# Banded one-hot matmuls in the edge-to-visit setup, and a new split of the final scale and offset work between the vector and GpSimd engines

A Trainium2 kernel in raw Bass, reviewed for correctness before it was run.

## The reference

~~~python
import numpy as np
import jax
import jax.numpy as jnp
def _softmax(x, axis=-1):
    return jax.nn.softmax(x, axis=axis)
def _gelu(x):
    return jax.nn.gelu(x, approximate=True)
def _silu(x):
    return jax.nn.silu(x)
def _sigmoid(x):
    return jax.nn.sigmoid(x)
def _layernorm(x, axis=-1, eps=1e-05):
    m = jnp.mean(x, axis=axis, keepdims=True)
    v = jnp.var(x, axis=axis, keepdims=True)
    return (x - m) / jnp.sqrt(v + eps)
def _scatter_add(tgt, idx, src, axis=0):
    return tgt.at[idx].add(src)
def _segment_sum(src, seg, n):
    return jax.ops.segment_sum(src, seg, n)
kernel_name = 'mk_gnn_resnorm_d2_gnn_r8_8d16bc'
def setup_inputs(seed: int=0):
    np.random.seed(seed)
    _w = jnp.asarray
    def _rec_inputs():
        import jax
        import jax.numpy as jnp
        _gk = jax.random.key(seed)
        x = -0.0006008 + 1.001 * jax.random.normal(jax.random.fold_in(_gk, 1), (6250, 256), jnp.float32)
        src = jax.random.randint(jax.random.fold_in(_gk, 2), (100000,), 0, 6250, jnp.int32)
        dst = jax.random.randint(jax.random.fold_in(_gk, 3), (100000,), 0, 6250, jnp.int32)
        _o = jnp.argsort(dst, stable=True)
        src = src[_o]
        dst = dst[_o]
        edge_type_8 = jax.random.randint(jax.random.fold_in(_gk, 13), (100000,), 0, 8, jnp.int32)
        return (x, src, dst, edge_type_8)
    x, src, dst, edge_type_8 = _rec_inputs()
    def _L0_gnn_setup():
        import jax, jax.numpy as jnp
        import numpy as np
        N_NODES = 1250
        N_EDGES = 40000
        D = 256
        def _mean_aggregate(x, src, dst, n_nodes):
            msg = x[src]
            summed = jax.ops.segment_sum(msg, dst, num_segments=n_nodes)
            deg = jax.ops.segment_sum(jnp.ones((src.shape[0],), x.dtype), dst, num_segments=n_nodes)
            return summed / jnp.maximum(deg, 1.0)[:, None]
        def _sage_conv(x, src, dst, Wl, bl, Wr, n_nodes):
            mean_nb = _mean_aggregate(x, src, dst, n_nodes)
            return mean_nb @ Wl.T + bl + x @ Wr.T
        key = jax.random.key(seed)
        ks = jax.random.split(key, 9)
        x = jax.random.normal(ks[0], (N_NODES, D), dtype=jnp.float32)
        edge_index = jax.random.randint(ks[1], (2, N_EDGES), 0, N_NODES, dtype=jnp.int32)
        s = 1.0 / np.sqrt(D)
        W1l = jax.random.uniform(ks[2], (D, D), jnp.float32, -s, s)
        b1l = jax.random.uniform(ks[3], (D,), jnp.float32, -s, s)
        W1r = jax.random.uniform(ks[4], (D, D), jnp.float32, -s, s)
        W2l = jax.random.uniform(ks[5], (D, D), jnp.float32, -s, s)
        b2l = jax.random.uniform(ks[6], (D,), jnp.float32, -s, s)
        W2r = jax.random.uniform(ks[7], (D, D), jnp.float32, -s, s)
        return {'x': x, 'edge_index': edge_index, 'W1l': W1l, 'b1l': b1l, 'W1r': W1r, 'W2l': W2l, 'b2l': b2l, 'W2r': W2r}
    _L0_gnn_all = _L0_gnn_setup()
    _L0_gnn_in = {k: v for k, v in _L0_gnn_all.items() if k in ('W1l', 'b1l', 'W1r', 'W2l', 'b2l', 'W2r')}
    del _L0_gnn_all
    def _L1_gnn_setup():
        import jax, jax.numpy as jnp
        import numpy as np
        N_NODES = 2500
        N_EDGES = 40000
        NUM_RELS = 8
        DIM = 256
        BN_EPS = 1e-05
        key = jax.random.key(seed)
        k1, k2, k3, k4, k5 = jax.random.split(key, 5)
        h = jax.random.normal(k1, (N_NODES, DIM), dtype=jnp.float32)
        weight = jax.random.normal(k2, (NUM_RELS, DIM, DIM), dtype=jnp.float32) * 0.05
        gamma = jnp.ones((DIM,), dtype=jnp.float32)
        beta = jnp.zeros((DIM,), dtype=jnp.float32)
        src = jax.random.randint(k3, (N_EDGES,), 0, N_NODES, dtype=jnp.int32)
        dst = jax.random.randint(k4, (N_EDGES,), 0, N_NODES, dtype=jnp.int32)
        rel = jax.random.randint(k5, (N_EDGES,), 0, NUM_RELS, dtype=jnp.int32)
        return {'h': h, 'weight': weight, 'gamma': gamma, 'beta': beta, 'src': src, 'dst': dst, 'rel': rel}
    _L1_gnn_all = _L1_gnn_setup()
    _L1_gnn_in = {k: v for k, v in _L1_gnn_all.items() if k in ('weight', 'gamma', 'beta')}
    del _L1_gnn_all
    return {'x': x, 'src': src, 'dst': dst, 'edge_type_8': edge_type_8, 'L0_gnn_W1l': _L0_gnn_in['W1l'], 'L0_gnn_b1l': _L0_gnn_in['b1l'], 'L0_gnn_W1r': _L0_gnn_in['W1r'], 'L0_gnn_W2l': _L0_gnn_in['W2l'], 'L0_gnn_b2l': _L0_gnn_in['b2l'], 'L0_gnn_W2r': _L0_gnn_in['W2r'], 'L1_gnn_weight': _L1_gnn_in['weight'], 'L1_gnn_gamma': _L1_gnn_in['gamma'], 'L1_gnn_beta': _L1_gnn_in['beta']}
def reference(x, src, dst, edge_type_8, L0_gnn_W1l, L0_gnn_b1l, L0_gnn_W1r, L0_gnn_W2l, L0_gnn_b2l, L0_gnn_W2r, L1_gnn_weight, L1_gnn_gamma, L1_gnn_beta):
    import jax
    import jax.numpy as jnp
    def _L0_gnn_ref(x, edge_index, W1l, b1l, W1r, W2l, b2l, W2r):
        import jax, jax.numpy as jnp
        import numpy as np
        N_NODES = 1250
        N_EDGES = 40000
        D = 256
        def _mean_aggregate(x, src, dst, n_nodes):
            msg = x[src]
            summed = jax.ops.segment_sum(msg, dst, num_segments=n_nodes)
            deg = jax.ops.segment_sum(jnp.ones((src.shape[0],), x.dtype), dst, num_segments=n_nodes)
            return summed / jnp.maximum(deg, 1.0)[:, None]
        def _sage_conv(x, src, dst, Wl, bl, Wr, n_nodes):
            mean_nb = _mean_aggregate(x, src, dst, n_nodes)
            return mean_nb @ Wl.T + bl + x @ Wr.T
        src, dst = (edge_index[0], edge_index[1])
        n = x.shape[0]
        h = jax.nn.relu(_sage_conv(x, src, dst, W1l, b1l, W1r, n))
        h = jax.nn.relu(_sage_conv(h, src, dst, W2l, b2l, W2r, n))
        out = _sage_conv(h, src, dst, W2l, b2l, W2r, n)
        return out
    def _L1_gnn_ref(h, weight, gamma, beta, src, dst, rel):
        import jax, jax.numpy as jnp
        import numpy as np
        N_NODES = 2500
        N_EDGES = 40000
        NUM_RELS = 8
        DIM = 256
        BN_EPS = 1e-05
        all_h = jnp.einsum('ni,rio->nro', h, weight)
        msg = all_h[src, rel]
        agg = jax.ops.segment_sum(msg, dst, num_segments=h.shape[0])
        mean = jnp.mean(agg, axis=0)
        var = jnp.mean(jnp.square(agg - mean), axis=0)
        out = (agg - mean) * jax.lax.rsqrt(var + BN_EPS) * gamma + beta
        return out
    edge_index = jnp.stack([src, dst])
    x = _layernorm(x + _L0_gnn_ref(x, edge_index, L0_gnn_W1l, L0_gnn_b1l, L0_gnn_W1r, L0_gnn_W2l, L0_gnn_b2l, L0_gnn_W2r), axis=-1)
    x = _layernorm(x + _L1_gnn_ref(x, L1_gnn_weight, L1_gnn_gamma, L1_gnn_beta, src, dst, edge_type_8), axis=-1)
    return x
_drawn_inputs = setup_inputs
def setup_inputs(seed=0):
    import zlib
    import numpy as np
    out = dict(_drawn_inputs(seed))
    spreads = {'L1_gnn_gamma': (1.0, 0.2), 'L1_gnn_beta': (0.0, 0.1)}
    factors = {'L0_gnn_b1l': 6.967}
    for name, (base, spread) in spreads.items():
        noise = np.random.default_rng([zlib.crc32(name.encode()), seed]).standard_normal(out[name].shape)
        drawn = base * np.exp(spread * noise) if base else spread * noise
        out[name] = jnp.asarray(drawn.astype(out[name].dtype))
    for name, factor in factors.items():
        out[name] = (out[name] * factor).astype(out[name].dtype)
    return out
~~~

## The kernel before

This version passed the check below.

Parts that the change does not touch are left out, as marked.

~~~python
import numpy as np
import concourse.bass as bass
from concourse import mybir
from contextlib import ExitStack
P = 128
N_NODES = 6250
D = 256
N_EDGES = 100000
RELS = 8
EPS = 1e-5
BLOCKS = -(-N_NODES // P)
LAST_ROWS = N_NODES - (BLOCKS - 1) * P
WHOLE_TILES = N_EDGES // P
LAST_EDGES = N_EDGES - WHOLE_TILES * P
QUAD = 4
RUN = 4
G_SLOTS = QUAD * RUN
RUNS = -(-N_EDGES // (P * G_SLOTS))
QUADS = RUNS * RUN
TILES = QUADS * QUAD
VISITS = QUADS + BLOCKS - 1
CHUNKS = -(-TILES // P)
BOUNDS = BLOCKS + 1
KC = D // P
GROUP = 7
GROUPS = BLOCKS // GROUP
OFFSET_GROUPS = 5
FAR = 1 << 16
CONSTANTS = 14
SAGE = 3
G_WIDTH = D + 16
VT = VISITS * QUAD
HALF = VT // 2
HALF_RELS = RELS // 2
SOURCE_LOTS = ((0, 4), (4, CHUNKS))
assert GROUPS * GROUP == BLOCKS and RUNS % 2 == 1 and HALF <= 512 and QUADS * QUAD * P > N_EDGES
def build_gnn(nc, x, src, dst, rel, W1l, b1l, W1r, W2l, b2l, W2r, Wrel, gamma, beta, out):
    fp32, bf16, i32 = mybir.dt.float32, mybir.dt.bfloat16, mybir.dt.int32
    ALU = mybir.AluOpType
    ACT = mybir.ActivationFunctionType
    ds = bass.ds
    tables = [x] + [nc.dram_tensor(f"node_table_{n}", [BLOCKS * P, D], fp32) for n in range(1, SAGE)]
    rel_table = nc.dram_tensor("node_relation_table", [BLOCKS * P * RELS, D], fp32)
    ctx = ExitStack()
    with ctx:
        def sb(name, shape, dt):
            return ctx.enter_context(nc.sbuf_tensor(name, shape, dt))
        def sem(name):
            return ctx.enter_context(nc.semaphore(name))
        X = sb("X", [P, BLOCKS, D], fp32)
        H = sb("H", [P, BLOCKS, D], fp32)
        G = sb("G", [P, G_SLOTS, G_WIDTH], fp32)
        M = sb("M", [P, 2, QUAD, P], fp32)
        rel_dst = sb("rel_dst", [P, VT], fp32)
        node_idx = sb("node_idx", [P, CHUNKS * P], i32)
        rel_idx = sb("rel_idx", [P, CHUNKS * P], i32)
        run_idx = sb("run_idx", [P, 2, G_SLOTS], i32)
        stage = sb("stage", [P, 2, RELS * D], fp32)
        ident = sb("ident", [P, P], fp32)
        ones = sb("ones", [P, P], fp32)
        zrow = sb("zrow", [1, 2 * D], bf16)
        node_iota = sb("node_iota", [P, P], bf16)
        eps = sb("eps", [P, 1], fp32)
        bounds = sb("bounds", [1, BOUNDS], i32)
# ... lines 65 to 74 left out
        wrel = sb("wrel", [P, KC, RELS * D], fp32)
        stats = sb("stats", [P, GROUP, 6], fp32)
        moments = sb("moments", [P, GROUP, 2], fp32)
        rstd = sb("rstd", [P, GROUP], fp32)
        nbias = sb("nbias", [P, GROUP], fp32)
        gamma_b, beta_b, scale_b, shift = (sb(name, [P, D], fp32)[:, :] for name in ("gamma_b", "beta_b", "scale_b", "shift"))
        square = sb("square", [P, 2, D], fp32)
        flat = H[:, :, :].rearrange("p b d -> p (b d)")
# ... lines 83 to 86 left out
        EC = CHUNKS * P
# ... lines 88 to 108 left out
        banks = ctx.enter_context(nc.psum_tensor("banks", [P, 8, 512], fp32))
        AGG, TURN, LIN, REL = 0, 2, 3, 4
# ... lines 111 to 159 left out
        projected = sem("projected")
        left_taken = sem("left_taken")
        root_kept = sem("root_kept")
        table_out = [sem("table_out0"), sem("table_out1")]
        y_stats = sem("y_stats")
        y_moments = sem("y_moments")
        y_root = sem("y_root")
        y_rstd = sem("y_rstd")
        x1_ready = sem("x1_ready")
        x1_kept = sem("x1_kept")
        x1_turned = sem("x1_turned")
        x1T_ready = sem("x1T_ready")
        rel_done = sem("rel_done")
        low_taken = sem("low_taken")
        high_taken = sem("high_taken")
        rel_out = [sem("rel_out0"), sem("rel_out1")]
        first_copied = sem("first_copied")
        first_summed = sem("first_summed")
        shift_ready = sem("shift_ready")
        sq_ready = sem("sq_ready")
        sums_done = sem("sums_done")
        bn_step = sem("bn_step")
        bn_root = sem("bn_root")
        scale_ready = sem("scale_ready")
        offset_ready = sem("offset_ready")
        offset_added = sem("offset_added")
        offset_added_2 = sem("offset_added_2")
        scaled = sem("scaled")
        z_ready = sem("z_ready")
        z_stats = sem("z_stats")
        z_moments = sem("z_moments")
        z_root = sem("z_root")
        z_rstd = sem("z_rstd")
        norm_ready = sem("norm_ready")
        normed = sem("normed")
        out_done = [sem("out_done0"), sem("out_done1")]
        def wait_apart(eng, semaphore, value):
            if not isinstance(value, int):
                value = eng.to_reg(value)
            eng.wait_ge(made, 1)
            eng.wait_ge(semaphore, value)
        def over_blocks(eng, steps, peel=1):
            deep = max(lag for lag, _ in steps)
            first = deep + peel
            last = first + (BLOCKS - first) // 2 * 2
            def blocks(i, parity, known):
                for lag, step in steps:
                    if not known or 0 <= i - lag < BLOCKS:
                        step(i - lag, (parity - lag) & 1)
            for i in range(first):
                blocks(i, i & 1, True)
            with eng.Fori(first, last - 1, 2) as i:
                blocks(i, first & 1, False)
                blocks(i + 1, (first + 1) & 1, False)
            for i in range(last, BLOCKS + deep):
                blocks(i, i & 1, True)
        def is_first(j):
            return isinstance(j, int) and j == 0
        def ahead(j, k):
            return min(j + k, BLOCKS) if isinstance(j, int) else j + k
        block = ctx.enter_context(nc.Block())
        @block.sync
        def _(sp):
            whole = (CHUNKS - 1) * P * P
            tail = WHOLE_TILES - (CHUNKS - 1) * P
            def load_edges(arr, to, loaded):
                to3 = to.rearrange("p (c e) -> p c e", e=P)
                sp.dma_start(to3[:, 0:CHUNKS - 1, :],
                             arr[0:whole].rearrange("(c t e) -> t c e", t=P, e=P)).then_inc(loaded, 16)
                sp.dma_start(to3[0:tail, CHUNKS - 1, :],
                             arr[whole:whole + tail * P].rearrange("(t e) -> t e", e=P)).then_inc(loaded, 16)
                sp.dma_start(to3[tail:tail + 1, CHUNKS - 1, 0:LAST_EDGES],
                             arr[whole + tail * P:N_EDGES].rearrange("(t e) -> t e", t=1)).then_inc(loaded, 16)
            def load_x(g):
                b0, nb = g * GROUP, GROUP - (g == GROUPS - 1)
                sp.dma_start(X[:, b0:b0 + nb, :], x[b0 * P:(b0 + nb) * P, :].rearrange(
                    "(b p) d -> p b d", p=P)).then_inc(x_in[g], 16)
# ... lines 237 to 249 left out
            def load_norm():
                for to, v in ((gamma_b, gamma), (beta_b, beta)):
                    sp.dma_start(to, v.rearrange("(a d) -> a d", a=1).to_broadcast([P, D])).then_inc(norm_in, 16)
            sp.wait_ge(pads, 3)
            load_edges(src, src_i, src_in)
# ... lines 255 to 261 left out
            for n in range(SAGE + 1):
                idx = node_idx if n < SAGE else rel_idx
                def copy_run(run, parity):
                    half = (parity + n) % 2
                    if n > 0 or not isinstance(run, int) or run >= 2:
                        for k in range(RUN):
                            sp.wait_ge(g_in[k], run * (16 * QUAD) + 16 * QUAD * (n * RUNS - 1))
                    sp.dma_start(run_idx[:, half, :], idx[:, ds(run * G_SLOTS, G_SLOTS)]
                                 ).then_inc(run_copied[half], 16)
                sp.wait_ge(node_idx_ready if n < SAGE else rel_idx_ready, len(SOURCE_LOTS))
                peeled = (max(later) // 2 + 1) * 2 if n == 0 else 2
                for run in range(peeled):
# ... lines 274 to 281 left out
            for g in range(GROUPS):
                b0, nb = g * GROUP, GROUP - (g == GROUPS - 1)
                sp.wait_ge(normed, GROUP * (g + 1))
                sp.dma_start(out[b0 * P:(b0 + nb) * P, :].rearrange("(b p) d -> p b d", p=P),
                             H[:, b0:b0 + nb, :]).then_inc(out_done[g % 2], 16)
            sp.dma_start(out[(BLOCKS - 1) * P:N_NODES, :], H[0:LAST_ROWS, BLOCKS - 1, :]).then_inc(out_done[1], 16)
            sp.wait_ge(out_done[0], 16 * ((GROUPS + 1) // 2))
            sp.wait_ge(out_done[1], 16 * (GROUPS // 2 + 1))
        @block.gpsimd
        def _(pool):
            gp = nc.gpsimd
            for to, v in ((dst_i, FAR), (src_i, 0), (typ_i, 0)):
                gp.memset(to[:, (CHUNKS - 1) * P:], v).then_inc(pads, 1)
            gp.memset(X[:, BLOCKS - 1, :], 0.0).then_inc(xpad, 1)
            gp.memset(ident[:, :], 0.0).then_inc(made, 1)
# ... lines 297 to 299 left out
            def count(to, width, step, base, by_partition):
                gp.iota(to, pattern=[[step, width]], base=base, channel_multiplier=by_partition,
                        allow_small_or_imprecise_dtypes=True).then_inc(made, 1)
            count(thresholds, 64, P, 0, 0)
            gp.iota(fourth_i, pattern=[[0, 1]], base=0, channel_multiplier=1).then_inc(made, 1)
            count(part_iota, 1, 1, 0, 1)
            gp.iota(visit_iota.rearrange("p (w i) -> p w i", i=QUAD), pattern=[[1, VISITS], [0, QUAD]], base=0,
                    channel_multiplier=0, allow_small_or_imprecise_dtypes=True).then_inc(made, 1)
            gp.memset(minus_block, -float(P)).then_inc(made, 1)
            gp.memset(ones_b, 1.0).then_inc(made, 1)
            count(tile_iota, CHUNKS, P, -QUAD, 1)
            count(column_iota, VT, 1, 0, 0)
            count(node_iota[:, :], P, 1, -P, 0)
            gp.memset(ones[:, :], 1.0).then_inc(made, 1)
# ... lines 314 to 316 left out
            for n in range(SAGE + 1):
                idx = node_idx if n < SAGE else rel_idx
                table = tables[n] if n < SAGE else rel_table
                freed = n * (QUADS - 1)
                if 0 < n < SAGE:
                    for parity in range(2):
                        pool.wait_ge(table_out[parity], 16 * n * ((BLOCKS + 1 - parity) // 2))
                elif n == SAGE:
                    for parity in range(2):
                        pool.wait_ge(rel_out[parity], 16 * ((BLOCKS + 1 - parity) // 2))
                def gathers(run, parity, first=False):
                    for s in range(G_SLOTS):
                        k = s // QUAD
                        if s == 0:
                            half = (parity + n) % 2
                            wait_apart(pool, run_copied[half], run * 8 + 8 * (n * RUNS - half + 2))
                        if s % QUAD == 0 and not first:
                            wait_apart(pool, quad_free, run * RUN + (freed + k + 1 - RUN))
                        gp.indirect_dma_start(
                            out=G[:, s, 0:D], out_offset=None, in_=table[:, :],
                            in_offset=bass.IndirectOffsetOnAxis(ap=run_idx[:, half, s:s + 1], axis=0),
                        ).then_inc(g_in[k], 16)
                gathers(0, 0, first=True)
                gathers(1, 1)
                with pool.Fori(2, RUNS - 2, 2) as run:
                    gathers(run, 0)
                    gathers(run + 1, 1)
                gathers(RUNS - 1, 0)
            pool.wait_ge(scale_ready, 1)
            for g in range(GROUPS):
                part = H[:, g * GROUP:(g + 1) * GROUP, :]
                gp.tensor_tensor(part, part, scale_b.unsqueeze(1).to_broadcast([P, GROUP, D]),
                                 ALU.mult).then_inc(scaled, 1)
            pool.wait_ge(offset_ready, 1)
            for g in range(OFFSET_GROUPS, GROUPS):
                part = X[:, g * GROUP:(g + 1) * GROUP, :]
                gp.tensor_tensor(part, part, shift.unsqueeze(1).to_broadcast([P, GROUP, D]),
                                 ALU.add).then_inc(offset_added_2, 1)
        @block.tensor
        def _(pe):
            te = nc.tensor
            pe.wait_ge(ident_ready, 1)
            def turn_sources(arr, ready, turned_):
                pe.wait_ge(ready, 1)
                for k, (c0, c1) in enumerate(SOURCE_LOTS):
                    for c in range(c0, c1):
                        last = te.transpose(banks[:, REL + k, (c - c0) * P:(c - c0 + 1) * P],
                                            arr[:, c * P:(c + 1) * P], ident[:, :])
                    last.then_inc(turned_, 1)
            turn_sources(src_f, src_ready, src_turned)
            pe.wait_ge(below_ready, CHUNKS)
            pe.wait_ge(fourth_ready, 2)
            for c in range(CHUNKS):
                te.matmul(banks[0:BOUNDS, AGG, 0:1], below[:, c * 64:c * 64 + BOUNDS], fourth,
                          start=(c == 0), stop=(c == CHUNKS - 1))
            for c in range(CHUNKS):
                last = te.matmul(banks[0:1, AGG + 1, 0:BOUNDS], fourth, below[:, c * 64:c * 64 + BOUNDS],
                                 start=(c == 0), stop=(c == CHUNKS - 1))
            last.then_inc(counted, 1)
            pe.wait_ge(made, CONSTANTS)
            pe.wait_ge(started_ready, 1)
            for h in range(2):
                last = te.matmul(banks[:, TURN + h, 0:HALF], ones_b[0:BLOCKS, :],
                                 started[0:BLOCKS, h * HALF:(h + 1) * HALF], start=True, stop=True)
            last.then_inc(spread, 1)
            for h in range(2):
                te.matmul(banks[:, AGG + h, 0:HALF], minus_block[0:BLOCKS, :],
                          started[0:BLOCKS, h * HALF:(h + 1) * HALF], start=True, stop=False)
            for c in range(CHUNKS):
                pe.wait_ge(at_tile_ready, c + 1)
                if c == 0:
                    pe.wait_ge(split_ready, 2)
                for h in range(2):
                    for part in (dst_high, dst_low):
                        last = te.matmul(banks[:, AGG + h, 0:HALF], part[:, c * P:(c + 1) * P],
                                         at_tile[c % 2][:, h * HALF:(h + 1) * HALF], start=False,
                                         stop=(c == CHUNKS - 1 and part is dst_low))
                last.then_inc(rel_summed, 1)
            pe.wait_ge(node_idx_ready, len(SOURCE_LOTS))
            turn_sources(typ_f, typ_ready, typ_turned)
            pe.wait_ge(weights_in, 64)
            pe.wait_ge(rel_idx_ready, len(SOURCE_LOTS))
            for n in range(4):
                for k in range(KC):
                    for o in range(KC):
                        last = te.transpose(banks[:, REL + n, (k * KC + o) * P:(k * KC + o + 1) * P],
                                            w_in[n][:, o, k * P:(k + 1) * P], ident[:, :])
                last.then_inc(weights_turned, 1)
            pe.wait_ge(weights_ready, 4)
            pe.wait_ge(biases_in, 32)
            pe.wait_ge(bounds_ready, 1)
            pe.wait_ge(rel_dst_ready, 1)
            pe.sem_inc(m_free, 1)
            for n in range(SAGE + 1):
                before = n * BLOCKS
                wl, wr = (wT[0], wT[1]) if n == 0 else (wT[2], wT[3])
                bias = biases[0:1, min(n, 1), :]
                def visit(run, k, b, parity):
                    pe.wait_ge(m_ready, run * RUN + b + (k + n * VISITS + 1))
                    pe.wait_ge(g_in[k], run * (16 * QUAD) + 16 * QUAD * (n * RUNS + 1))
                    width = D + (n == 0)
                    for i in range(QUAD):
                        last = te.matmul(banks[:, AGG + (parity + before) % 2, 0:width],
                                         M[:, (k + parity + n * VISITS) % 2, i, :], G[:, k * QUAD + i, 0:width],
                                         start=False, stop=False, skip_group_check=True)
                        if i == 0:
                            last.then_inc(m_free, 1)
                    return last
                def visits(b, parity):
                    if n > 0 or not isinstance(b, int) or b >= 2:
                        pe.wait_ge(agg_read, b + (before - 1))
                    te.matmul(banks[:, AGG + (parity + before) % 2, 0:D + (n == 0)], zrow[0:1, 0:P],
                              zrow[0:1, 0:D + (n == 0)], start=True, stop=False, skip_group_check=True)
                    lo = te.value_load(bounds[0:1, ds(b, 1)], min_val=0, max_val=QUADS - 1)
                    hi = te.value_load(bounds[0:1, ds(b + 1, 1)], min_val=0, max_val=QUADS - 1)
                    with pe.Fori(lo >> 2, (hi >> 2) + 1) as run:
                        for k in range(RUN):
                            quad = run * RUN + k
                            with te.If((quad - lo) * (hi - 1 - quad) >= 0):
                                visit(run, k, b, parity).then_inc(quad_free, 1)
                            with te.If(quad == hi):
                                visit(run, k, b, parity).then_inc(agg_done, 1)
                def turn(j, parity):
# ... lines 440 to 444 left out
                    for k in range(KC):
                        last = te.transpose(banks[:, TURN, (KC + k) * P:(KC + k + 1) * P],
                                            h_now[:, k * P:(k + 1) * P], ident[:, :])
                    last.then_inc(turn_done, 1)
                def linear(j, parity):
                    pe.wait_ge(turn_read, j + (before + 1))
# ... lines 451 to 453 left out
                    for k in range(2 * KC):
                        last = te.matmul(banks[:, LIN, 0:D], turned[:, k, :], (wl, wr)[k // KC][:, k % KC, :],
                                         start=False, stop=(k == 2 * KC - 1))
                    last.then_inc(lin_done, 1)
                def turn_h(j, parity):
                    pe.wait_ge(lin_read, j + (before + 1))
                    if not is_first(j):
                        pe.wait_ge(hT_ready, j)
                    for k in range(KC):
                        last = te.transpose(banks[:, REL, k * P:(k + 1) * P], h_next[:, k * P:(k + 1) * P], ident[:, :])
                    last.then_inc(hT_done, 1)
                def project(j, parity):
                    pe.wait_ge(hT_ready, j + 1)
# ... lines 467 to 473 left out
                    for k in range(KC):
                        last = te.matmul(banks[:, REL + 2, 0:D], hT[:, k, :], wT[3][:, k, :],
                                         start=False, stop=(k == KC - 1))
                    last.then_inc(projected, 1)
                def turn_x1(j, parity):
                    pe.wait_ge(x1_ready, j + 1)
# ... lines 480 to 483 left out
                    for k in range(KC):
                        last = te.transpose(banks[:, TURN, k * P:(k + 1) * P], x1_now[:, k * P:(k + 1) * P],
                                            ident[:, :])
                    last.then_inc(x1_turned, 1)
                def relations(j, parity):
                    pe.wait_ge(x1T_ready, j + 1)
                    for q in range(4):
# ... lines 491 to 495 left out
                        if q % 2 == 1:
                            last.then_inc(rel_done, 1)
                def sum_first(j, parity):
                    if isinstance(j, int) and j == 0:
                        pe.wait_ge(first_copied, 1)
                        te.matmul(banks[:, TURN, 0:D], ones[:, :], mean[:, :], start=True,
                                  stop=True).then_inc(first_summed, 1)
                def sums(j, parity):
                    rows = LAST_ROWS if isinstance(j, int) and j == BLOCKS - 1 else P
# ... lines 505 to 508 left out
                    te.matmul(banks[:, LIN, D:2 * D], ones[0:rows, :], square[0:rows, parity, :],
                              start=False, stop=False, skip_group_check=True).then_inc(sums_done, 1)
                if n == 0:
                    over_blocks(pe, [(0, visits), (1, turn), (1, linear)])
# ... lines 513 to 517 left out
                else:
                    pe.wait_ge(lin_read, (SAGE - 1) * BLOCKS)
                    te.matmul(banks[:, LIN, 0:2 * D], zrow[0:1, 0:P], zrow[0:1, :],
                              start=True, stop=False, skip_group_check=True)
                    over_blocks(pe, [(0, visits), (0, sum_first), (1, sums)])
        @block.vector
        def _(dve):
# ... lines 525 to 534 left out
            dve.wait_ge(made, 4)
            ve.tensor_scalar(fourth_i, fourth_i, QUAD - 1, None, ALU.bitwise_and).then_inc(fourth_ready, 1)
            dve.wait_ge(fourth_ready, 1)
            ve.tensor_scalar(fourth, fourth_i, float(QUAD - 1), None, ALU.is_equal).then_inc(fourth_ready, 1)
            dve.wait_ge(dst_ready, 1)
            for c in range(CHUNKS):
                ve.tensor_scalar(below[:, c * 64:(c + 1) * 64], thresholds, dst_f[:, (c + 1) * P - 1:(c + 1) * P],
                                 None, ALU.is_gt).then_inc(below_ready, 1)
            ve.tensor_scalar(dst_low_i, dst_i, 255, None, ALU.bitwise_and).then_inc(low_ready, 1)
            dve.wait_ge(low_ready, 1)
            ve.tensor_copy(dst_low, dst_low_i).then_inc(split_ready, 1)
            dve.wait_ge(split_ready, 1)
            ve.tensor_tensor(dst_high, dst_f, dst_low, ALU.subtract).then_inc(split_ready, 1)
            dve.wait_ge(counted, 1)
            ve.tensor_tensor(first_visit[0:BOUNDS, :], banks[0:BOUNDS, AGG, 0:1], part_iota[0:BOUNDS, :],
                             ALU.add).then_inc(first_ready, 1)
            ve.tensor_copy(bounds[0:1, :], banks[0:1, AGG + 1, 0:BOUNDS]).then_inc(bounds_ready, 1)
            dve.wait_ge(first_ready, 1)
            dve.wait_ge(made, CONSTANTS)
            ve.tensor_scalar(started[0:BLOCKS, :], visit_iota[0:BLOCKS, :], first_visit[0:BLOCKS, :],
                             None, ALU.is_ge).then_inc(started_ready, 1)
            dve.wait_ge(typ_in, 16 * 3)
            ve.scalar_tensor_tensor(out=typ_f, in0=src_i, scalar=float(RELS), in1=typ_i,
                                    op0=ALU.mult, op1=ALU.add).then_inc(typ_ready, 1)
            dve.wait_ge(spread, 1)
            for h in range(2):
                ve.scalar_tensor_tensor(out=tile_of[:, h * HALF:(h + 1) * HALF], in0=banks[:, TURN + h, 0:HALF],
                                        scalar=-float(QUAD), in1=column_iota[:, h * HALF:(h + 1) * HALF],
                                        op0=ALU.mult, op1=ALU.add).then_inc(tile_of_ready, 1)
            dve.wait_ge(tile_of_ready, 2)
            for c in range(CHUNKS):
                if c >= 2:
                    dve.wait_ge(rel_summed, c - 1)
                ve.tensor_scalar(at_tile[c % 2], tile_of, tile_iota[:, c:c + 1], None,
                                 ALU.is_equal).then_inc(at_tile_ready, 1)
            dve.wait_ge(rel_summed, CHUNKS)
            for h in range(2):
                last = ve.tensor_copy(rel_dst[:, h * HALF:(h + 1) * HALF], banks[:, AGG + h, 0:HALF])
            last.then_inc(rel_dst_ready, 1)
            take_sources(typ_turned, rel_idx, rel_idx_ready)
            dve.wait_ge(rel_dst_ready, 1)
            dve.wait_ge(bounds_ready, 1)
            for n in range(SAGE + 1):
                before = n * BLOCKS
                def selections(b, parity):
                    lo = ve.value_load(bounds[0:1, ds(b, 1)], min_val=0, max_val=QUADS - 1)
                    hi = ve.value_load(bounds[0:1, ds(b + 1, 1)], min_val=0, max_val=QUADS - 1)
                    with dve.Fori(lo, hi + 1) as quad:
                        dve.wait_ge(m_free, quad + b + (n * VISITS + 1))
                        ve.tensor_tensor(
                            M[:, (quad + b + n * VISITS) & 1, :, :],
                            node_iota[:, :].unsqueeze(1).to_broadcast([P, QUAD, P]),
                            rel_dst[:, ds((quad + b) * QUAD, QUAD)].unsqueeze(2).to_broadcast([P, QUAD, P]),
                            ALU.is_equal).then_inc(m_ready, 1)
                def degrees(j, parity):
                    dve.wait_ge(agg_done, j + 1)
                    ve.tensor_scalar(rdeg[:, ds(j, 1)], banks[:, AGG + parity, D:D + 1], 1.0, None,
                                     ALU.max).then_inc(deg_clamped, 1)
                    wait_apart(dve, deg_clamped, j + 1)
                    ve.reciprocal(rdeg[:, ds(j, 1)], rdeg[:, ds(j, 1)]).then_inc(deg_ready, 1)
                def keep_root(j, parity):
                    dve.wait_ge(projected, j + 1)
                    ve.tensor_tensor(H[:, j, :], banks[:, REL + 2, 0:D], X[:, j, :], ALU.add).then_inc(root_kept, 1)
                def layernorm(j, parity):
                    dve.wait_ge(agg_done, j + (before + 1))
                    if not isinstance(j, int) or j > 0:
                        dve.wait_ge(x1_turned, j)
                        dve.wait_ge(x1_kept, j)
                    ve.scalar_tensor_tensor(out=x1_now[:, :], in0=banks[:, AGG + (parity + before) % 2, 0:D],
                                            scalar=rdeg[:, ds(j, 1)], in1=H[:, j, :], op0=ALU.mult,
                                            op1=ALU.add).then_inc(agg_read, 1)
                    dve.wait_ge(agg_read, j + (before + 1))
# ... lines 607 to 612 left out
                    ve.tensor_scalar(x1_now[:, :], x1_now[:, :], moments[:, 0, 0:1], rstd[:, 0:1], ALU.subtract,
                                     ALU.mult).then_inc(x1_ready, 1)
                def take_high(j, parity):
                    if not isinstance(j, int) or j >= 2:
# ... lines 617 to 620 left out
                def deviations(j, parity):
                    bank = AGG + (parity + before) % 2
                    dve.wait_ge(agg_done, j + (before + 1))
                    if isinstance(j, int) and j == 0:
                        ve.tensor_copy(mean[:, :], banks[:, bank, 0:D]).then_inc(first_copied, 1)
                        dve.wait_ge(first_summed, 1)
                        ve.tensor_scalar(shift, banks[:, TURN, 0:D], 1.0 / P, None, ALU.mult).then_inc(shift_ready, 1)
                        dve.wait_ge(shift_ready, 1)
                    ve.tensor_tensor(H[:, j, :], banks[:, bank, 0:D], shift, ALU.subtract).then_inc(agg_read, 1)
# ... lines 630 to 633 left out
                elif n == 2:
                    over_blocks(dve, [(0, selections), (2, take_high), (0, layernorm)], peel=2)
                else:
                    over_blocks(dve, [(0, selections), (0, deviations)])
            steps = [0]
# ... lines 639 to 643 left out
            dve.wait_ge(sums_done, BLOCKS)
            then(ve.tensor_scalar(mean[:, 0:D], banks[:, LIN, 0:D], 1.0 / N_NODES, None, ALU.mult))
            then(ve.tensor_tensor(shift, mean[:, 0:D], mean[:, 0:D], ALU.mult))
            then(ve.scalar_tensor_tensor(out=scale_b, in0=banks[:, LIN, D:2 * D], scalar=1.0 / N_NODES,
                                         in1=shift, op0=ALU.mult, op1=ALU.subtract))
            dve.wait_ge(bn_root, 1)
            then(ve.reciprocal(scale_b, scale_b))
            then(ve.tensor_tensor(scale_b, scale_b, gamma_b, ALU.mult))
            ve.tensor_tensor(mean[:, 0:D], mean[:, 0:D], scale_b, ALU.mult).then_inc(scale_ready, 1)
            dve.wait_ge(scale_ready, 1)
            ve.tensor_tensor(shift, beta_b, mean[:, 0:D], ALU.subtract).then_inc(offset_ready, 1)
            dve.wait_ge(offset_ready, 1)
            for g in range(GROUPS + 1):
                b0 = g * GROUP
                xg, zg = (arr[:, min(b0, BLOCKS - GROUP):min(b0 + GROUP, BLOCKS), :] for arr in (X, H))
                if g < OFFSET_GROUPS:
                    ve.tensor_tensor(xg, xg, shift.unsqueeze(1).to_broadcast([P, GROUP, D]),
                                     ALU.add).then_inc(offset_added, 1)
                if g > 0:
                    dve.wait_ge(z_root, g)
                    ve.reciprocal(rstd[:, :], rstd[:, :]).then_inc(z_rstd, 1)
                    dve.wait_ge(z_rstd, g)
                    ve.scalar_tensor_tensor(out=nbias[:, :], in0=moments[:, :, 0], scalar=-1.0, in1=rstd[:, :],
                                            op0=ALU.mult, op1=ALU.mult).then_inc(norm_ready, 1)
                if g == GROUPS:
                    break
                if g < OFFSET_GROUPS:
                    dve.wait_ge(offset_added, g + 1)
                else:
                    dve.wait_ge(offset_added_2, g + 1 - OFFSET_GROUPS)
                dve.wait_ge(scaled, g + 1)
                ve.tensor_tensor(zg, zg, xg, ALU.add).then_inc(z_ready, 1)
                dve.wait_ge(z_ready, g + 1)
                for i in range(GROUP):
                    ve.bn_stats(stats[:, i, :], H[:, b0 + i, :]).then_inc(z_stats, 1)
                dve.wait_ge(z_stats, b0 + GROUP)
                if g > 0:
                    dve.wait_ge(norm_ready, g)
                    dve.wait_ge(normed, b0)
                for i in range(GROUP):
                    ve.bn_aggr(moments[:, i, :], stats[:, i, :]).then_inc(z_moments, 1)
        @block.scalar
        def _(act):
            sc = nc.scalar
            for n in range(4):
                act.wait_ge(weights_turned, n + 1)
                sc.activation(wT[n][:, :, :], banks[:, REL + n, :].rearrange("p (k o) -> p k o", k=KC),
                              ACT.Copy).then_inc(weights_ready, 1)
            for n in range(SAGE + 1):
                before = n * BLOCKS
                def means(j, parity):
                    act.wait_ge(agg_done, j + (before + 1))
                    if n == 0:
                        act.wait_ge(deg_ready, j + 1)
                    if n > 0 or not isinstance(j, int) or j > 0:
                        act.wait_ge(turn_done, j + before)
                    if n == 0 and is_first(j):
                        act.wait_ge(x_in[0], 16)
                    elif n == 0 and isinstance(j, int) and j == GROUP - 1:
                        for g in range(1, GROUPS):
                            act.wait_ge(x_in[g], 16 if g < GROUPS - 1 else 32)
                    sc.activation(h_now[:, :], (X if n == 0 else H)[:, j, :], ACT.Copy)
                    sc.activation(mean[:, :], banks[:, AGG + (parity + before) % 2, 0:D], ACT.Copy,
                                  scale=rdeg[:, ds(j, 1)]).then_inc(agg_read, 1)
                def take_turned(j, parity):
# ... lines 709 to 713 left out
                def hidden(j, parity):
                    wait_apart(act, lin_done, j + (before + 1))
                    if n == 0:
                        sc.activation(H[:, j, :], banks[:, LIN, 0:D], ACT.Relu).then_inc(lin_read, 1)
                    else:
                        if not is_first(j):
                            act.wait_ge(hT_done, j)
# ... lines 721 to 781 left out
            act.wait_ge(bn_step, 3)
            sc.activation(scale_b, scale_b, ACT.Sqrt, bias=eps[:, :]).then_inc(bn_root, 1)
            for g in range(GROUPS):
                act.wait_ge(z_moments, (g + 1) * GROUP)
                sc.activation(rstd[:, :], moments[:, :, 1], ACT.Sqrt, bias=eps[:, :]).then_inc(z_root, 1)
                act.wait_ge(norm_ready, g + 1)
# ... lines 788 to 791 left out
_INS = ['x', 'src', 'dst', 'edge_type_8', 'L0_gnn_W1l', 'L0_gnn_b1l', 'L0_gnn_W1r', 'L0_gnn_W2l', 'L0_gnn_b2l',
        'L0_gnn_W2r', 'L1_gnn_weight', 'L1_gnn_gamma', 'L1_gnn_beta']
_OUT = ((N_NODES, D), 'float32')
def kernel(**inputs):
# ... lines 796 to 799 left out
    for name in _INS:
        a = np.ascontiguousarray(inputs[name])
        arrays[f"in_{name}"] = a
        args.append(nc.dram_tensor(f"in_{name}", a.shape, mybir.dt.from_np(a.dtype), kind="ExternalInput").ap())
    args.append(nc.dram_tensor("result", _OUT[0], mybir.dt.from_np(np.dtype(_OUT[1])), kind="ExternalOutput").ap())
# ... lines 805 to 807 left out
~~~

## The change

In the setup phase, each chunk of 128 edge tiles can land only in a band of visit columns, because the visit column of tile t is t + 4·b for some block b from 0 to 48. The new helper `chunk_columns` gives that band, so the selection on the vector engine and the accumulating matmuls cover only the columns that can be nonzero. In the last phase, the vector engine now scales group 0 itself instead of waiting for GpSimd. GpSimd in exchange takes one more group of the shift addition, which shortens the wait before the final layernorm starts.

~~~diff
--- before.py
+++ after.py
@@ -23,9 +23,9 @@
 BOUNDS = BLOCKS + 1
 KC = D // P
 GROUP = 7
 GROUPS = BLOCKS // GROUP
-OFFSET_GROUPS = 5
+OFFSET_GROUPS = 4
 FAR = 1 << 16
 CONSTANTS = 14
 SAGE = 3
 G_WIDTH = D + 16
@@ -33,8 +33,11 @@
 HALF = VT // 2
 HALF_RELS = RELS // 2
 SOURCE_LOTS = ((0, 4), (4, CHUNKS))
 assert GROUPS * GROUP == BLOCKS and RUNS % 2 == 1 and HALF <= 512 and QUADS * QUAD * P > N_EDGES
+def chunk_columns(c, h=None):
+    first, end = c * P, min(VT, (c + 1) * P + (BLOCKS - 1) * QUAD)
+    return (first, end) if h is None else (max(first, h * HALF), min(end, (h + 1) * HALF))
 def build_gnn(nc, x, src, dst, rel, W1l, b1l, W1r, W2l, b2l, W2r, Wrel, gamma, beta, out):
     fp32, bf16, i32 = mybir.dt.float32, mybir.dt.bfloat16, mybir.dt.int32
     ALU = mybir.AluOpType
     ACT = mybir.ActivationFunctionType
@@ -183,8 +186,9 @@
         scale_ready = sem("scale_ready")
         offset_ready = sem("offset_ready")
         offset_added = sem("offset_added")
         offset_added_2 = sem("offset_added_2")
+        first_scaled = sem("first_scaled")
         scaled = sem("scaled")
         z_ready = sem("z_ready")
         z_stats = sem("z_stats")
         z_moments = sem("z_moments")
@@ -342,9 +346,9 @@
                     gathers(run, 0)
                     gathers(run + 1, 1)
                 gathers(RUNS - 1, 0)
             pool.wait_ge(scale_ready, 1)
-            for g in range(GROUPS):
+            for g in range(1, GROUPS):
                 part = H[:, g * GROUP:(g + 1) * GROUP, :]
                 gp.tensor_tensor(part, part, scale_b.unsqueeze(1).to_broadcast([P, GROUP, D]),
                                  ALU.mult).then_inc(scaled, 1)
             pool.wait_ge(offset_ready, 1)
@@ -380,18 +384,19 @@
                                  started[0:BLOCKS, h * HALF:(h + 1) * HALF], start=True, stop=True)
             last.then_inc(spread, 1)
             for h in range(2):
                 te.matmul(banks[:, AGG + h, 0:HALF], minus_block[0:BLOCKS, :],
-                          started[0:BLOCKS, h * HALF:(h + 1) * HALF], start=True, stop=False)
+                          started[0:BLOCKS, h * HALF:(h + 1) * HALF], start=True, stop=False,
+                          skip_group_check=True)
             for c in range(CHUNKS):
                 pe.wait_ge(at_tile_ready, c + 1)
                 if c == 0:
                     pe.wait_ge(split_ready, 2)
                 for h in range(2):
-                    for part in (dst_high, dst_low):
-                        last = te.matmul(banks[:, AGG + h, 0:HALF], part[:, c * P:(c + 1) * P],
-                                         at_tile[c % 2][:, h * HALF:(h + 1) * HALF], start=False,
-                                         stop=(c == CHUNKS - 1 and part is dst_low))
+                    a, z = chunk_columns(c, h)
+                    for part in (dst_high, dst_low) if a < z else ():
+                        last = te.matmul(banks[:, AGG + h, a - h * HALF:z - h * HALF], part[:, c * P:(c + 1) * P],
+                                         at_tile[c % 2][:, a:z], start=False, stop=False, skip_group_check=True)
                 last.then_inc(rel_summed, 1)
             pe.wait_ge(node_idx_ready, len(SOURCE_LOTS))
             turn_sources(typ_f, typ_ready, typ_turned)
             pe.wait_ge(weights_in, 64)
@@ -564,9 +569,10 @@
             dve.wait_ge(tile_of_ready, 2)
             for c in range(CHUNKS):
                 if c >= 2:
                     dve.wait_ge(rel_summed, c - 1)
-                ve.tensor_scalar(at_tile[c % 2], tile_of, tile_iota[:, c:c + 1], None,
+                a, z = chunk_columns(c)
+                ve.tensor_scalar(at_tile[c % 2][:, a:z], tile_of[:, a:z], tile_iota[:, c:c + 1], None,
                                  ALU.is_equal).then_inc(at_tile_ready, 1)
             dve.wait_ge(rel_summed, CHUNKS)
             for h in range(2):
                 last = ve.tensor_copy(rel_dst[:, h * HALF:(h + 1) * HALF], banks[:, AGG + h, 0:HALF])
@@ -670,9 +676,14 @@
                 if g < OFFSET_GROUPS:
                     dve.wait_ge(offset_added, g + 1)
                 else:
                     dve.wait_ge(offset_added_2, g + 1 - OFFSET_GROUPS)
-                dve.wait_ge(scaled, g + 1)
+                if g == 0:
+                    ve.tensor_tensor(zg, zg, scale_b.unsqueeze(1).to_broadcast([P, GROUP, D]),
+                                     ALU.mult).then_inc(first_scaled, 1)
+                    dve.wait_ge(first_scaled, 1)
+                else:
+                    dve.wait_ge(scaled, g)
                 ve.tensor_tensor(zg, zg, xg, ALU.add).then_inc(z_ready, 1)
                 dve.wait_ge(z_ready, g + 1)
                 for i in range(GROUP):
                     ve.bn_stats(stats[:, i, :], H[:, b0 + i, :]).then_inc(z_stats, 1)
~~~

## The check

The check is the build for the chip, then a run in the instruction-level simulator with its race detector on. The run must end, and the outputs must be finite and agree with the reference within bounds. The ways it can end:

A. it passes
B. a data race: two accesses to the same memory (SBUF, PSUM or DRAM) that nothing orders, a PSUM bank conflict among them
C. a semaphore race: a wait that different increments can meet, or an increment or clear that is not ordered with a wait and can change what the wait sees
D. deadlock or hang: instructions wait on each other for ever, whether the build finds the cycle, the simulator stops, or the run times out
E. NaN or inf turns up in an output or on the way
F. wrong values: finite, but they differ from the reference by more than the check allows
G. a read of memory that was never written or still holds another tile's data, or an access out of bounds
H. the build refuses the kernel: no space, an operand or instruction that the hardware rules do not allow, or a check of the builder such as low-precision accumulation
I. the chip stops the program with an error

## The review, before the run

**Band of columns (values).** `started` counts the blocks begun at a visit, so `tile_of` is column − 4(b+1). `tile_iota` has base −QUAD and holds 128c + p − 4. A match therefore means column = 128c + p + 4b.
- With p in 0..127 and b in 0..48, the columns run from 128c to 128c + 127 + 192. `(c + 1) * P + (BLOCKS - 1) * QUAD` is exactly the exclusive end.
- The count of started blocks is never 0. Threshold 0 lies above no destination, so `first_visit[0]` is 0.
- VT = 976 covers the last visit, 195 + 48 = 243. Every column dropped would have been a zero product.

**Halves, HALF = 488.**

| c | band | h = 0 | h = 1 |
|---|---|---|---|
| 0 | 0–320 | 0–320 | empty |
| 1 | 128–448 | 128–448 | empty |
| 2 | 256–576 | 256–488 | 488–576 |
| 3 | 384–704 | 384–488 | 488–704 |
| 4 | 512–832 | empty | 512–832 |
| 5 | 640–960 | empty | 640–960 |
| 6 | 768–976 | empty | 768–976 |

An empty half gives a ≥ z and the loop runs over `()`. Each chunk has at least one nonempty half, so `last` is always a matmul of this chunk. `rel_summed` still rises once per chunk, to 7. PSUM columns `a - h * HALF:z - h * HALF` stay within 0..488, inside one bank.

**`at_tile` reads.** The vector engine writes exactly `chunk_columns(c)`, and the matmuls read the two halves of that same interval, so no unwritten or stale column is read. Reuse of `at_tile[c % 2]` is still held by `dve.wait_ge(rel_summed, c - 1)`, which covers chunk c−2. PE still waits `at_tile_ready, c + 1`.

**PSUM accumulation.** The `minus_block` matmul with `start=True` covers 0:HALF in both banks, so every column has its written bit before any `start=False` matmul adds to part of it. No other `start=True` hits those banks until pass 0.
- The Trainium skill's PSUM page states that the last-matmul flag has no effect, so a missing `stop=True` changes no value.
- The group check is skipped on every matmul of this group. `visits` and `sums` already write banks left with `stop=False, skip_group_check=True`, and those banks are read by other engines. The next start in AGG, the `zrow` matmul, also skips the check.
- `rel_dst` is copied after `rel_summed` reaches CHUNKS.

**Group 0 scaling on the vector engine.** This is the place that deserves the least trust, because H group 0 moves to another engine.
- H was written by `deviations`, which increments `agg_read`. The statistics chain on it ends in `sums_done`, and `dve.wait_ge(sums_done, BLOCKS)` precedes the scaling. That orders the H writes and the statistics reads before it. GpSimd relied on the same chain through `scale_ready`. The waits inside that chain are partly left out, but they are unchanged.
- `scale_b` is finished under `then(...)`. The vector engine also waits on `scale_ready` and `offset_ready` before the loop.
- The in-place multiply increments `first_scaled`, and the wait for 1 precedes the addition into `zg`. GpSimd starts at group 1, so no second writer remains.

**Counts.** `scaled` gets 6 increments, for groups 1..6. The waits are `scaled >= g` for g = 1..6, in the same order. `offset_added` gets 4, waited as 1..4. `offset_added_2` gets 3, for groups 4, 5 and 6, waited as g − 3 = 1, 2, 3. No wait exceeds its supply.

**X group 4.** It is now shifted by GpSimd after `offset_ready`, as groups 5 and 6 already were. The vector engine skips it and waits for the increment. `shift` is only read by then.

**Deadlock.** GpSimd needs only `scale_ready` and `offset_ready`. Both are raised before the vector engine waits on GpSimd.

**Legality and numerics.** The broadcast multiply has the shape of the existing `shift` addition. The slices are on access patterns that were already sliced, and one extra semaphore is a small addition. The same fp32 multiply and add run on another engine. `for part in (...) if a < z else ():` parses as intended.

Chances: A 94%, B 2%, C 0.5%, D 0.5%, E 0.5%, F 1%, G 0.5%, H 1%, I 0%.

Forecast: A

## The result

The version passed the check.

## Which parts matter

Each of these was run through the same check:

- the change without its part at lines 390 to 393 (from `for part in (dst_high, dst_low):`) of the kernel before: read memory that it had not written, or went out of bounds ("RuntimeError: Attempt to read data for sbuf tensor H (id: 7) accessed memory that's partially uninitialized")
- the change without its part at lines 568 to 674 (from `ve.tensor_scalar(at_tile[c % 2], tile_of, tile_iota[:, c:c + 1], None,`) of the kernel before: deadlocked ("DeadlockException: Deadlock detected! / simulate(): machine quiescent with 21 timeline(s) still parked — deadlock: /   core 0 I-336: parked on SemWait { wait: SyncWait { sync_type: semaphore, id: 196, ant_name: Some("normed"), wait_mode: sem_ge_imm, wait_value: Some(49), wait_reg: None }, receive_overhead_ns: 0 }")

## Why

The version rests on two pairs of edits. In each pair one edit fails without the other: the narrowed selection without the narrowed matmuls, and GpSimd's shorter loop without the shifted wait. The two runs with a part left out bear on these.

**Band on both sides of `at_tile`.** The vector engine writes only `at_tile[c % 2][:, a:z]`. The matmuls read `at_tile[c % 2][:, a:z]` after clipping the same interval to a half.
- With the old full-width matmuls kept, the run stopped on "accessed memory that's partially uninitialized" in tensor H, so the selection's storage appears to lie in H; its definition is left out.
- For c = 0 the band is 0 to 320, while the old h = 0 matmul reads 0 to 488, which leaves 168 columns unwritten. The word "partially" fits that read, but the message names no instruction.

**Width of the band.** `tile_of` is the column minus 4·(b + 1), and `tile_iota` holds 128c + p − 4. A match therefore has column = 128c + p + 4b, with p up to 127 and b up to 48. The last column is 128c + 319, and `(c + 1) * P + (BLOCKS - 1) * QUAD` is the exclusive end 128c + 320. VT is 976, and the last tile's last column is 783 + 192 = 975. An end four columns shorter could drop a match, if the last block visits one of a chunk's last four tiles, and so give wrong destinations (not run).

**Accumulation over partial columns.** The `minus_block` matmul still covers `0:HALF` in both banks with `start=True`. Every column is thus written before a band adds to part of it. Had that opening matmul been narrowed too, columns first reached by a later chunk would have lost their block term (not run). `stop=False` with `skip_group_check=True` was accepted by the build and simulator.

**Progress of `rel_summed`.** Chunks 0, 1, 4, 5 and 6 have one empty half. No chunk has two, so `last.then_inc(rel_summed, 1)` always sits on a matmul of its own chunk, and the semaphore reaches 7.

**Group 0 of the scaling.** GpSimd now loops over `range(1, GROUPS)` and raises `scaled` six times. The waits `dve.wait_ge(scaled, g)` ask for 1 to 6.
- The second run restored both vector engine parts: the full-width selection and `dve.wait_ge(scaled, g + 1)`. The wide selection only writes more columns than the matmuls read. The old wait asks for 7 at g = 6, which six increments never reach.
- In code order, the vector engine at g = 6 first raises `norm_ready` to 6, then passes `offset_added_2` at 3, and then stops at `scaled` 7. It never raises `z_moments` to 49, which the scalar engine's last trip waits for.
- The sync engine, after six output stores, waits for `normed` at `GROUP * (g + 1)` = 49. That is the parked wait printed. The stop at `scaled` is read from the counts; the message does not print it.

**Order on H and the offset.** The vector engine scales after `dve.wait_ge(sums_done, BLOCKS)`, waits on `first_scaled`, and only then adds. GpSimd no longer touches group 0. `OFFSET_GROUPS = 4` gives four increments of `offset_added` and three of `offset_added_2`, which match the waits.

The evidence does not test the new offset split or the skipped group checks alone. The second run also does not separate its two parts.

## On a chip

The missing `stop=True` should not matter on a chip, since the Trainium skill's PSUM page reports that the last-matmul flag has no observable effect. The vector engine's scaling of group 0 reads two SBUF inputs while GpSimd reads SBUF; by the skill's SBUF page one can block the other, so any gain in time is open. No chip run is shown.

## The review in hindsight

The review forecast A, and the version passed. Two of its steps decided it, and the runs with a part left out bear on both.

The first is the line that the vector engine "writes exactly `chunk_columns(c)`, and the matmuls read the two halves of that same interval". The run with the old matmuls failed on a read of unwritten memory in H, which fits such columns.

The second is the count of `scaled`: six increments against waits for 1 to 6. With the old wait restored, the need is seven and the run deadlocked.

The table of halves also closed the less obvious risk of a chunk with no matmul to carry its `rel_summed` increment. The review gave its least trust to the move of group 0 to the vector engine; that place held, and the order through `sums_done` and `first_scaled` was argued from quoted lines. No real flaw stands out.

## What to carry to other kernels

When a producer is narrowed to part of a buffer, check that every consumer reads nothing outside that interval, preferably computed by the same expression; here a consumer left at full width read memory that was never written. When one trip of a loop moves to another engine, recount the increments, recheck every wait on that semaphore and the order of the moved work: here one wait asking for seven where six are raised is a deadlock. The wait that a deadlock message prints may lie several engines downstream of the missing increment, so follow it back through the counts.
